# A change to a kernel

A Trainium2 kernel in raw Bass. Each change is traced through the code before it is run; then its result is given, and at the end why.

## The inputs

From the reference program:

~~~python
kernel_name = 'mk_prb_d4_jaxref_r8_f64f32'
~~~

The reference program's inputs, by name, type and shape:

~~~text
L0_attn_x: float32 [8, 512, 128]
L0_attn_Wqkv: float32 [128, 384]
L0_attn_Wproj: float32 [128, 128]
L0_attn_bproj: float32 [128]
L0_attn_q_scale: float32 [8]
L0_attn_k_scale: float32 [8]
L0_ffn_gate_w: float32 [10, 128]
L0_ffn_gate_b: float32 [10]
L0_ffn_expert_w: float32 [8, 128, 128]
L0_ffn_expert_b: float32 [8, 128]
L1_attn_Wq: float32 [64, 128]
L1_attn_bq: float32 [64]
L1_attn_Wk: float32 [64, 128]
L1_attn_bk: float32 [64]
L1_attn_Wv: float32 [64, 128]
L1_attn_bv: float32 [64]
L1_attn_decay: float32 [64]
L1_attn_Wo: float32 [128, 64]
L1_attn_bo: float32 [128]
L1_ffn_gate_w: float32 [8, 128]
L1_ffn_w1: float32 [8, 128, 128]
L1_ffn_w2: float32 [8, 128, 128]
L2_attn_Wq: float32 [512, 128]
L2_attn_Wk: float32 [512, 128]
L2_attn_Wv: float32 [1024, 128]
L2_ffn_w1_w: float32 [512, 128]
L2_ffn_w1_s: float32 [512]
L2_ffn_w2_w: float32 [512, 128]
L2_ffn_w2_s: float32 [512]
L2_ffn_h1_w: float32 [512, 512]
L2_ffn_h1_s: float32 [512]
L2_ffn_h2_w: float32 [512, 512]
L2_ffn_h2_s: float32 [512]
L2_ffn_w3_w: float32 [128, 512]
L2_ffn_w3_s: float32 [128]
L3_attn_xw: float32 [128]
L3_attn_rW: float32 [128, 128]
L3_attn_kW: float32 [128, 128]
L3_attn_vW: float32 [128, 128]
L3_attn_gW: float32 [128, 128]
L3_attn_r_la: float32 [64, 128]
L3_attn_r_lb: float32 [128, 64]
L3_attn_r_ll: float32 [128]
L3_attn_k_la: float32 [64, 128]
L3_attn_k_lb: float32 [128, 64]
L3_attn_k_ll: float32 [128]
L3_attn_v_la: float32 [64, 128]
L3_attn_v_lb: float32 [128, 64]
L3_attn_v_ll: float32 [128]
L3_attn_g_la: float32 [64, 128]
L3_attn_g_lb: float32 [128, 64]
L3_attn_g_ll: float32 [128]
L3_attn_d_la: float32 [64, 128]
L3_attn_d_lb: float32 [128, 64]
L3_attn_d_ll: float32 [128]
L3_attn_ln_w: float32 [8]
L3_attn_ln_b: float32 [8]
L3_attn_oW: float32 [128, 128]
L3_attn_init_state: float32 [16, 8, 8]
L3_attn_u: float32 [128]
L3_ffn_W1: float32 [512, 128]
L3_ffn_b1: float32 [512]
L3_ffn_W2: float32 [128, 512]
L3_ffn_b2: float32 [128]
~~~

## The kernel

This version passes the check below. Parts that the changes do not touch are left out, as marked.

~~~python
from contextlib import ExitStack
import numpy as np
import concourse.bass as bass
from concourse import mybir
F32 = mybir.dt.float32
BF16 = mybir.dt.bfloat16
ALU = mybir.AluOpType
ACT = mybir.ActivationFunctionType
AX_X = mybir.AxisListType.X
B, T, D = 8, 512, 128
NTOK = B * T
P = 128
NBLK = T // P
NT = NTOK // P
EPS = 1e-5
H0, HD0 = 16, 8
E0, E0_TRUE = 10, 8
# ... lines 18 to 71 left out
def packed(v):
# ... lines 73 to 76 left out
    first = {
# ... lines 78 to 137 left out
    return [common, first, second, third, third_whole, fourth]
# ... lines 139 to 152 left out
def layer_norm(nc, ctx, sh, xc, ps, x_loaded=None):
# ... lines 154 to 157 left out
    def ahead(eng, n, first, second, between=None):
        for b in range(n):
            first(b)
        if between:
            between(eng)
        with eng.Fori(0, B - n) as b:
            first(b + n)
# ... lines 165 to 167 left out
    def tensor(pe):
        def mean(b):
# ... lines 170 to 179 left out
        ahead(pe, 3, mean, variance, between)
# ... lines 181 to 183 left out
            nc.vector.tensor_tensor(xc[:, at(b)], x[:, at(b)], ps[:, b, :], ALU.subtract).then_inc(centred, 1)
        def scale(b):
            dve.wait_ge(rstd_done, b + 1)
            nc.vector.tensor_tensor(xn[:, at(b)], xc[:, at(b)], xn[:, at(b)], ALU.mult).then_inc(normed, 1)
        ahead(dve, 4, centre, scale)
    def scalar(act):
        def square(b):
            act.wait_ge(centred, b + 1)
            nc.scalar.activation(xn[:, at(b)], xc[:, at(b)], ACT.Square).then_inc(squared, 1)
        def rstd(b):
            act.wait_ge(var_done, b + 1)
            nc.scalar.activation(xn[:, at(b)], ps[:, b, :], ACT.Ln, bias=sh["eps"][:, 0:1])
            act.drain()
            nc.scalar.activation(xn[:, at(b)], xn[:, at(b)], ACT.Exp, scale=-0.5).then_inc(rstd_done, 1)
        act.wait_ge(sh["eps_set"], 2)
        ahead(act, 2, square, rstd)
    return tensor, vector, scalar, normed
def gate_logits(nc, xn, gate, ps, n, tiles):
    for t in tiles:
        last = nc.tensor.matmul(ps[:, t * n:(t + 1) * n], xn[:, t * P:(t + 1) * P], gate, start=True, stop=True)
    return last
def over(a, n):
    return a.unsqueeze(2).broadcast_to([a.shape[0], a.shape[1], n])
def probabilities(nc, dve, lg, stat, exped_in, exped, n):
    nc.vector.reduce_max(stat[:, 0:NT], lg[:, :, :], AX_X)
    dve.drain()
    nc.vector.tensor_tensor(lg[:, :, :], lg[:, :, :], over(stat[:, 0:NT], n), ALU.subtract).then_inc(exped_in, 1)
    dve.wait_ge(exped, 1)
    nc.vector.reduce_sum(stat[:, 0:NT], lg[:, :, :], AX_X)
    dve.drain()
    nc.vector.reciprocal(stat[:, NT:2 * NT], stat[:, 0:NT])
    dve.drain()
    nc.vector.tensor_tensor(lg[:, :, :], lg[:, :, :], over(stat[:, NT:2 * NT], n), ALU.mult)
    dve.drain()
def precedence(nc, dve, p, first, n):
    for e in range(n):
        for others, before in ((slice(0, e), ALU.is_ge), (slice(e, n), ALU.is_gt)):
            count = others.stop - others.start
            if count:
                nc.vector.tensor_tensor(first[:, :, e, others], p[:, :, others], over(p[:, :, e], count), before)
    dve.drain()
AHEAD1 = 5
VARIANCES_AHEAD1 = 3
SCALED_AHEAD1 = 1
def slot0(use):
    return ring_order0().index(use) % RING0
def centre_bank1(b):
    first, second, last = (2 * slot0(("centre1", n)) for n in range(3))
    return [first, first + 1, second, last, last + 1, BANK_Y0, first, first + 1][b]
def variance_bank1(b):
    return BANK_O0 if b % 2 else 2 * slot0(("centre1", 1)) + 1
SETS = H0
LAG = 2
# ... lines 237 to 247 stand in the diff
            if s in (0, 1):
                order.append(("rep", b, 2 + s))
            if s == 2 and b + 1 < B:
                order.append(("qk", b + 1))
            if s == 3 and b > 0:
                order.append(("nd", b - 1))
            if s == 5 and b + 1 < B:
                order.append(("v", b + 1))
            if s == 7 and b + 1 < B:
                order.append(("ms", b + 1))
            if s in (14, 15) and b + 1 < B:
                order.append(("rep", b + 1, s - 14))
    return order + [("nd", B - 1)] + [("centre1", n) for n in range(3)]
def layer0_mix(nc, sh):
    x, xn, w = sh["x"], sh["xn"], sh["w"][0]
    turn_of = {use: n for n, use in enumerate(ring_order0())}
    with ExitStack() as ctx:
        sb = lambda name, shape, dt=F32: ctx.enter_context(nc.sbuf_tensor(name, shape, dt))
        sem = lambda name: ctx.enter_context(nc.semaphore(name))
        stacks = {"q": [sb(f"q_stack{i}", [P, 4, T]) for i in range(2)],
                  "k": [sb(f"k_stack{i}", [P, 4, T]) for i in range(2)]}
        sel = sb("sel", [P, 4, P])
        v = [sb(f"v{i}", [P, NBLK, H0, 32]) for i in range(2)]
        probs = [sb(f"probs0_{i}", [P, 4, T]) for i in range(3)]
        qk, sq, inv = sb("qk", [P, 2, T]), sb("sq", [P, 2, T]), sb("inv", [P, 2, T])
        high, low = sb("qk_high", [P, 2, T]), sb("qk_low", [P, 2, T])
        o_sb = sb("o_sb", [P, 4, T])
        nd, rden, on = sb("nd", [P, 2, T]), sb("rden", [P, T]), sb("on", [P, T])
        cwb = sb("cwb", [P, E0_TRUE, T])
        cwT = sb("cwT", [E0_TRUE, T])
        xe = sb("xe", [P, 3, T])
        lg, rank = sh["logits0"], sb("rank0", [P, NT, E0])
        first = cwb[:, :, :].rearrange("p e t -> p (e t)")[:, 0:NT * E0 * E0].rearrange("p (t e f) -> p t e f", t=NT, e=E0)
        stat, cw, cw_rows = sb("stat0", [P, 3 * NT]), sb("cw0", [P, NT, E0_TRUE]), sb("cw_rows0", [P, 2, P])
        bound = sb("bound", [P, 12])
        ps_ring = sh["ps01"][:, 0:2 * RING0, :].rearrange("p (r k) t -> p r k t", k=2)
        ps_o, ps_y = (sh["ps01"][:, n, :] for n in (BANK_O0, BANK_Y0))
        ring_done = [sem(f"ring0_done{i}") for i in range(RING0)]
        ring_read = [sem(f"ring0_read{i}") for i in range(RING0)]
        padded = sem("padded")
        sel_ready = sem("sel_ready")
        bound_ready = sem("bound_ready")
        squared, inv_ready = sem("squared"), sem("inv_ready")
        scaled = sem("scaled")
        split_ready = sem("split_ready")
        pv_done = sem("pv_done")
        o_copied, on_ready = sem("o_copied"), sem("on_ready")
        xe_ready, xe_used = sem("xe_ready"), sem("xe_used")
        y_done, x_added = sem("y_done"), sem("x_added")
        cw_loaded, biased = sem("cw_loaded"), sem("biased")
        route_pe, route_dve, exp_out, cw_stored = (sem(n) for n in ("route_pe", "route_dve", "exp_out", "cw_stored"))
        LOGITS, TURNED = 1, 2
        EXP_IN, COMBINED, ROWS = 1, 2, 3
# ... lines 301 to 304 left out
        taken_order = ("first s0", "first r0", "first s1", "first r1", "first s2", "first r2", "first s3", "first s4", "first r3", "first r4",
# ... lines 306 to 327 left out
        def _(sp):
# ... lines 329 to 333 left out
            sp.wait_ge(route_dve, ROWS)
            to = sh["cw_dram"].rearrange("e (k t p) -> k t e p", k=2, p=P)
            for k in range(2):
                sp.dma_start(to[k], cw_rows[:, k, :]).then_inc(cw_stored, 16)
            sp.wait_ge(cw_stored, 32)
            for b in range(B):
                if b:
                    sp.wait_ge(xe_ready, b * E0_TRUE)
                    sp.wait_ge(biased, b)
                here = sh["cw_dram"][:, at(b)]
                sp.dma_start(cwb[:, :, :], here.unsqueeze(0).broadcast_to([P, E0_TRUE, T])).then_inc(cw_loaded, 16)
                sp.dma_start(cwT[:, :], here).then_inc(cw_loaded, 16)
        @block.gpsimd
        def _(pool):
            for i in range(2):
                nc.gpsimd.memset(v[i][:, :, :, 9:32], 0.0).then_inc(padded, 1)
                nc.gpsimd.memset(v[i][:, :, :, 8:9], 1.0).then_inc(padded, 1)
            for b in range(B):
                was_read(pool, ("qk", b))
                nc.gpsimd.tensor_tensor(sq[:, :, :], qk[:, :, :], qk[:, :, :], ALU.mult).then_inc(squared, 1)
        @block.scalar
        def _(act):
            nc.scalar.preload_act_table_set("natural_log_exp_and_others")
            def first_rms(n):
                ps, read = filled(act, ("ms", 0))
                half = inv[:, n, :]
                taken = nc.scalar.activation(half, ps[:, n, :], ACT.Ln, bias=bound[:, 8:9])
                if n == 1:
                    taken.then_inc(read, 1)
                act.drain()
                nc.scalar.activation(half, half, ACT.Exp, scale=0.5)
                act.drain()
                nc.scalar.activation(half, half, ACT.Ln, bias=bound[:, 9:10])
                act.drain()
                nc.scalar.activation(half, half, ACT.Exp, scale=-1.0).then_inc(inv_ready, 1)
            def rms(b, step):
                if step == 0:
                    ps, read = filled(act, ("ms", b))
                    act.wait_ge(scaled, b)
                    nc.scalar.activation(inv[:, :, :], ps, ACT.Ln, bias=bound[:, 8:9]).then_inc(read, 1)
                elif step == 1:
                    nc.scalar.activation(inv[:, :, :], inv[:, :, :], ACT.Exp, scale=0.5)
                elif step == 2:
                    nc.scalar.activation(inv[:, :, :], inv[:, :, :], ACT.Ln, bias=bound[:, 9:10])
                else:
                    nc.scalar.activation(inv[:, :, :], inv[:, :, :], ACT.Exp, scale=-1.0).then_inc(inv_ready, 2)
                act.drain()
            def first_square(g):
                act.wait_ge(norm0_dve, norm0_order.index(f"c{g}") + 1)
                nc.scalar.activation(of_group(xn, g), centred_group(g), ACT.Square).then_inc(norm_taken, 1)
            def first_root(g):
                ps, read = filled(act, ("var", g))
                root = of_group(xn, g)
                nc.scalar.activation(root, ps[:, 0:len(GROUPS0[g]), :], ACT.Ln, bias=sh["eps"][:, 0:1]).then_inc(read, 1)
                act.drain()
                nc.scalar.activation(root, root, ACT.Exp, scale=-0.5).then_inc(norm_taken, 1)
            act.wait_ge(sh["eps_set"], 2)
# ... lines 391 to 400 stand in the diff
            for b in range(B):
                for s in range(SETS):
                    n = b * SETS + s
                    if n >= 3:
                        act.wait_ge(pv_done, n - 2)
                    if n == 1:
                        act.wait_ge(norm0_dve, len(norm0_order))
                    if n == ROUTED_AT:
                        act.wait_ge(route_dve, EXP_IN)
                        nc.scalar.activation(lg[:, :, :], lg[:, :, :], ACT.Exp).then_inc(exp_out, 1)
                    for half in range(2):
                        ps, read = filled(act, ("s", b, s, half))
                        nc.scalar.activation(probs[n % 3][:, 2 * half:2 * half + 2, :], ps, ACT.Exp,
                                             scale=float(HD0) ** -0.5).then_inc(read, 1)
                    if b + 1 < B and 7 <= s < 11:
                        rms(b + 1, s - 7)
            def square1(b):
                act.wait_ge(norm1_done, done_order.index(f"c{b}") + 1)
                nc.scalar.activation(xn[:, at(b)], bank1(centre_bank1(b)), ACT.Square).then_inc(norm_taken, 1)
            def rstd1(b):
                act.wait_ge(norm1_done, done_order.index(f"v{b}") + 1)
                nc.scalar.activation(xn[:, at(b)], bank1(variance_bank1(b)), ACT.Ln, bias=sh["eps"][:, 0:1]).then_inc(norm_taken, 1)
                act.drain()
                nc.scalar.activation(xn[:, at(b)], xn[:, at(b)], ACT.Exp, scale=-0.5).then_inc(norm_taken, 1)
            square1(0)
            for b in range(1, AHEAD1):
                square1(b)
                if b <= VARIANCES_AHEAD1:
                    rstd1(b - 1)
        @block.vector
        def _(dve):
            def bounds():
                nc.vector.tensor_tensor(bound[:, 0:8], w["qs_row"], w["ks_row"], ALU.mult)
                dve.drain()
                nc.vector.scalar_tensor_tensor(bound[:, 0:8], bound[:, 0:8], -1.0, bound[:, 0:8], ALU.mult, ALU.max)
                dve.drain()
                nc.vector.reduce_max(bound[:, 8:9], bound[:, 0:8], AX_X)
                dve.drain()
                nc.vector.tensor_scalar(bound[:, 11:12], w["shift_row"], bound[:, 8:9], -BOUND0, ALU.mult, ALU.mult)
                nc.vector.tensor_copy(bound[:, 10:11], w["shift_row"])
                dve.drain()
                nc.vector.memset(bound[:, 8:9], 2.0 ** -63)
                nc.vector.memset(bound[:, 9:10], 1e-8).then_inc(bound_ready, 1)
            def take_qk(b):
                ps, read = filled(dve, ("qk", b))
                nc.vector.tensor_copy(qk[:, :, :], ps).then_inc(read, 1)
            def take_v(b):
                ps, read = filled(dve, ("v", b))
                if b > 1:
                    dve.wait_ge(pv_done, (b - 1) * SETS)
                nc.vector.tensor_copy(v[b % 2][:, :, :, 0:8], ps[:, 0, :].rearrange("p (m h c) -> p m h c", m=NBLK, c=8)
                                      ).then_inc(read, 1)
            def first_scale_qk(n, scale):
# ... lines 454 to 470 left out
            def take_rep(b, i):
                name, n = ("q", "k")[i % 2], i // 2
                ps, read = filled(dve, ("rep", b, i))
                nc.vector.tensor_scalar(single(stacks[name][b % 2][:, 2 * n:2 * n + 2, :]), ps,
                                        bound[:, 10 + i % 2:11 + i % 2], None, ALU.add).then_inc(read, 1)
            def copy_o(b, g):
                dve.wait_ge(pv_done, b * SETS + 4 * g + 4)
                if b:
                    filled(dve, ("nd", b - 1))
                nc.vector.tensor_copy(o_sb[:, g, :], ps_o[:, :]).then_inc(o_copied, 1)
            def weigh(b, e):
                n = b * E0_TRUE + e
                if e == 0:
                    dve.wait_ge(cw_loaded, b * 32 + 32)
                if n >= 3:
                    dve.wait_ge(xe_used, n - 2)
                nc.vector.tensor_tensor(xe[:, n % 3, :], xn[:, at(b)], cwb[:, e, :], ALU.mult).then_inc(xe_ready, 1)
# ... lines 488 to 497 left out
                nc.vector.tensor_tensor(on[:, part], nd[:, 0, part], rden[:, part], ALU.mult).then_inc(on_ready, 1)
            def add(b):
                dve.wait_ge(y_done, b + 1)
                nc.vector.scalar_tensor_tensor(x[:, at(b)], ps_y[:, :], w["bproj0"], x[:, at(b)],
                                               ALU.add, ALU.add).then_inc(x_added, 1)
            def route_start():
                dve.wait_ge(route_pe, LOGITS)
                nc.vector.tensor_tensor(lg[:, :, :], ps_y[:, 0:NT * E0].rearrange("p (t e) -> p t e", e=E0),
                                        w["gate0_b"].unsqueeze(1).broadcast_to([P, NT, E0]), ALU.add)
                dve.drain()
                nc.vector.reduce_max(stat[:, 0:NT], lg[:, :, :], AX_X)
                dve.drain()
                nc.vector.tensor_tensor(lg[:, :, :], lg[:, :, :], over(stat[:, 0:NT], E0), ALU.subtract).then_inc(route_dve, 1)
            def route_probs():
                dve.wait_ge(exp_out, 1)
                nc.vector.reduce_sum(stat[:, 0:NT], lg[:, :, :], AX_X)
                dve.drain()
                nc.vector.reciprocal(stat[:, NT:2 * NT], stat[:, 0:NT])
                dve.drain()
                nc.vector.tensor_tensor(lg[:, :, :], lg[:, :, :], over(stat[:, NT:2 * NT], E0), ALU.mult)
                dve.drain()
            def route():
                nc.vector.reduce_sum(rank[:, :, :], first[:, :, :, :], AX_X)
                dve.drain()
                nc.vector.tensor_scalar(rank[:, :, :], rank[:, :, :], 1.5, None, ALU.is_lt)
                dve.drain()
                nc.vector.tensor_tensor(cw[:, :, :], lg[:, :, 0:E0_TRUE], rank[:, :, 0:E0_TRUE], ALU.mult)
                dve.drain()
                nc.vector.reduce_sum(stat[:, 0:NT], cw[:, :, :], AX_X)
                dve.drain()
                nc.vector.tensor_scalar(stat[:, NT:2 * NT], stat[:, 0:NT], 0.0, None, ALU.is_le)
                dve.drain()
                nc.vector.tensor_tensor(stat[:, 0:NT], stat[:, 0:NT], stat[:, NT:2 * NT], ALU.add)
                dve.drain()
                nc.vector.reciprocal(stat[:, 2 * NT:3 * NT], stat[:, 0:NT])
                dve.drain()
                nc.vector.tensor_tensor(cw[:, :, :], cw[:, :, :], over(stat[:, 2 * NT:3 * NT], E0_TRUE),
                                        ALU.mult).then_inc(route_dve, 1)
            def store_rows():
                dve.wait_ge(route_pe, TURNED)
                nc.vector.tensor_copy(cw_rows[:, :, :], ps_y[:, 0:2 * P].rearrange("p (k c) -> p k c", k=2)).then_inc(route_dve, 1)
            def first_centre(g):
                ps, read = filled(dve, ("mean", g))
                nc.vector.tensor_tensor(centred_group(g), of_group(x, g), ps[:, 0:len(GROUPS0[g]), :], ALU.subtract).then_inc(read, 1)
                dve.drain()
                dve.sem_inc(norm0_dve, 1)
            def first_scale(g):
                dve.wait_ge(norm_taken, taken_order.index(f"first r{g}") + 1)
                nc.vector.tensor_tensor(of_group(xn, g), centred_group(g), of_group(xn, g), ALU.mult).then_inc(norm0_dve, 1)
            nc.vector.memset(sh["eps"][:, 0:1], EPS).then_inc(sh["eps_set"], 1)
            nc.vector.memset(sh["eps"][:, 1:2], 1.0).then_inc(sh["eps_set"], 1)
            first_centre(0)
            first_centre(1)
            first_scale(0)
# ... lines 552 to 559 stand in the diff
            nc.vector.tensor_copy(single(sel[:, :, :]), w["select"].rearrange("p (s c) -> p s c", c=P)).then_inc(sel_ready, 1)
            first_centre(4)
            first_scale_qk(0, "qs_col")
            first_scale_qk(1, "ks_col")
            take_rep(0, 0)
            take_rep(0, 1)
            first_scale(3)
# ... lines 567 to 590 stand in the diff
                    weigh(b, 1)
                    add(b - 1)
                    weigh(b, 2)
                    copy_o(b, 1)
                    weigh(b, 3)
# ... lines 596 to 617 stand in the diff
            divide(B - 1, 0)
            divide(B - 1, 1)
            for b in range(SCALED_AHEAD1):
                dve.wait_ge(norm_taken, taken_order.index(f"r{b}") + 1)
                nc.vector.tensor_tensor(xn[:, at(b)], bank1(centre_bank1(b)), xn[:, at(b)], ALU.mult)
            add(B - 1)
        @block.tensor
        def _(pe):
            def project(b, n):
                ps, done = empty(pe, ("qk", b))
                if b == 0 and n == 0:
                    pe.wait_ge(sh["w_loaded"][0], 16)
                last = nc.tensor.matmul(ps[:, n, :], w["wq0" if n == 0 else "wk0"], xn[:, at(b)], start=True, stop=True)
                if n == 1:
                    last.then_inc(done, 1)
            def project_v(b):
                ps, done = empty(pe, ("v", b))
                for m in range(NBLK):
                    last = nc.tensor.matmul(ps[:, 0, m * P:(m + 1) * P], xn[:, b * T + m * P:b * T + (m + 1) * P], w["wv0"],
                                            start=True, stop=True)
                last.then_inc(done, 1)
            def mean_square(b, n):
                ps, done = empty(pe, ("ms", b))
                pe.wait_ge(squared, b + 1)
                last = nc.tensor.matmul(ps[:, n, :], sh["common"]["mean_head"], sq[:, n, :], start=True, stop=True)
                if n == 1:
                    last.then_inc(done, 1)
            def replicate(b, i):
                n, pair = i % 2, i // 2
                ps, done = empty(pe, ("rep", b, i))
                pe.wait_ge(split_ready, 2 * b + 1 + n)
                for part, of in enumerate((high, low)):
                    for k in range(2):
                        rows = slice(32 * (2 * pair + k), 32 * (2 * pair + k) + 32)
                        last = nc.tensor.matmul(ps[:, k, :], single(sel[rows, 2 * n + part, :]), single(of[rows, n, :]),
                                                start=(part == 0), stop=(part == 1))
                last.then_inc(done, 1)
            def scores(b, s, half):
                g, m = s // 4, s % 4
                ps, done = empty(pe, ("s", b, s, half))
                if half == 0 and m == 0 and g in (0, 2):
                    was_read(pe, ("rep", b, g))
                    was_read(pe, ("rep", b, g + 1))
                for k in range(2):
                    rows = slice(32 * (2 * half + k), 32 * (2 * half + k) + 32)
                    last = nc.tensor.matmul(ps[:, k, :], single(stacks["k"][b % 2][rows, g, m * P:(m + 1) * P]),
                                            single(stacks["q"][b % 2][rows, g, :]), start=True, stop=True)
                last.then_inc(done, 1)
            def times_v(n):
                b, s = n // SETS, n % SETS
                g, m = s // 4, s % 4
                was_read(pe, ("s", b, s, 0))
                was_read(pe, ("s", b, s, 1))
                if m == 0:
# ... lines 672 to 686 left out
            def expert(b, e):
                if e == 0 and b:
                    pe.wait_ge(x_added, b)
                n = b * E0_TRUE + e
                pe.wait_ge(xe_ready, n + 1)
                nc.tensor.matmul(ps_y[:, :], w["expert0"][:, e * P:(e + 1) * P], xe[:, n % 3, :],
                                 start=(e == 0), stop=False).then_inc(xe_used, 1)
            def expert_bias(b):
                pe.wait_ge(cw_loaded, b * 32 + 32)
                nc.tensor.matmul(ps_y[:, :], w["expert0_b"][0:E0_TRUE, :], cwT[:, :], start=False, stop=False).then_inc(biased, 1)
            def output(b):
                pe.wait_ge(on_ready, 2 * b + 2)
                nc.tensor.matmul(ps_y[:, :], w["wproj0"], on[:, :], start=False, stop=True).then_inc(y_done, 1)
            def centre1(b):
                empty(pe, ("centre1", (0, 0, 1, 2, 2)[b]))
                pe.wait_ge(x_added, b + 1)
                nc.tensor.matmul(bank1(centre_bank1(b)), sh["common"]["centre_all"], x[:, at(b)], start=True, stop=True).then_inc(norm1_done, 1)
            def square_mean1(b):
                pe.wait_ge(norm_taken, taken_order.index(f"c{b}") + 1)
                if b > 1:
                    pe.wait_ge(norm_taken, taken_order.index(f"v{b - 2}") + 1)
                elif b:
                    pe.wait_ge(o_copied, B * 4)
                nc.tensor.matmul(bank1(variance_bank1(b)), sh["common"]["mean_all"], xn[:, at(b)], start=True, stop=True).then_inc(norm1_done, 1)
            def turn_cw():
                pe.wait_ge(route_dve, COMBINED)
                for k in range(2):
                    last = nc.tensor.transpose(ps_y[:, k * P:(k + 1) * P],
                                               cw[:, :, :].rearrange("p (k t) e -> p k (t e)", k=2)[:, k, :],
                                               sh["common"]["ident"])
                last.then_inc(route_pe, 1)
            def first_mean(g):
                ps, done = empty(pe, ("mean", g))
                for n, b in enumerate(GROUPS0[g]):
                    if b in (0, B // 2):
                        pe.wait_ge(sh["x_loaded"][b // (B // 2)], 16)
                    last = nc.tensor.matmul(ps[:, n, :], sh["common"]["mean_all"], x[:, at(b)], start=True, stop=True)
                last.then_inc(done, 1)
            def first_variance(g):
                ps, done = empty(pe, ("var", g))
                pe.wait_ge(norm_taken, taken_order.index(f"first s{g}") + 1)
                for n, b in enumerate(GROUPS0[g]):
                    last = nc.tensor.matmul(ps[:, n, :], sh["common"]["mean_all"], xn[:, at(b)], start=True, stop=True)
                last.then_inc(done, 1)
            def normed(g):
                pe.wait_ge(norm0_dve, norm0_order.index(f"x{g}") + 1)
            def logits(g):
                normed(g)
                return gate_logits(nc, xn, w["gate0"], ps_y, E0, range(GROUPS0[g][0] * NBLK, (GROUPS0[g][-1] + 1) * NBLK))
            pe.wait_ge(sh["common_loaded"], 16)
            first_mean(0)
            first_mean(1)
            first_variance(0)
            first_mean(2)
            first_variance(1)
            normed(0)
            project(0, 0)
            project(0, 1)
# ... lines 745 to 762 stand in the diff
                    scores(b, s, 0)
# ... lines 764 to 778 stand in the diff
                        if s == 2:
                            project(b + 1, 0)
                            project(b + 1, 1)
                        if s == 5:
                            project_v(b + 1)
                        if s == 7:
                            mean_square(b + 1, 0)
                            mean_square(b + 1, 1)
                        if s in (14, 15):
                            replicate(b + 1, s - 14)
# ... lines 789 to 800 stand in the diff
                        times_v(n)
            for n in range(B * SETS - LAG, B * SETS):
                times_v(n)
            centre1(0)
            place(B - 1, 0)
            place(B - 1, 1)
            centre1(1)
            square_mean1(0)
            centre1(2)
            square_mean1(1)
            centre1(3)
            square_mean1(2)
            output(B - 1)
            centre1(4)
WAYS1 = 8
HS1 = 4
LEAD1 = 6
HALF1, FIRST1 = 4, 2
UP_SPLIT = 4
PIECES = 16
SCORES_MOVED = 32
CENTRE2, SQUARE2, VARIANCE2, ROOT2, SCALE2 = 42, 44, 48, 50, 52
STEPS1 = 9
BANK_LOGITS = centre_bank1(2)
BANK_COUNT, BANK_QV, BANK_K, BANK_KT, BANK_VT, BANK_A, BANK_S = (n for n in range(8) if n != BANK_LOGITS)
BANK_O, BANK_TURN = BANK_LOGITS, BANK_COUNT
def layer1_route_and_attend(nc, sh):
    x, xn, w = sh["x"], sh["xn"], sh["w"][1]
    with ExitStack() as ctx:
        sb = lambda name, shape, dt=F32: ctx.enter_context(nc.sbuf_tensor(name, shape, dt))
        sem = lambda name: ctx.enter_context(nc.semaphore(name))
        pr = sb("n1_prob", [P, NT, E1])
        first = sb("n1_first", [P, NT, E1, E1])
        tie = sb("n1_tie", [P, NT, E1, E1])[:, :, :, :]
        rank = sb("n1_rank", [P, NT, E1])
        mass = sb("n1_mass", [P, NT, E1])
        stat = sb("n1_stat", [P, 3 * NT])
        prk = sb("n1_prk", [P, 2, E1, 16])
        rkk = sb("n1_rkk", [P, 2, E1, 16])
        prT = sb("n1_prT", [P, 2 * P])
        rkT = sb("n1_rkT", [P, 2 * P])
        ge, eq = (a[:, :, :, :].rearrange("p k e g -> p (k e g)") for a in (prk, rkk))
        cum = sh["score_rows"]
        ones = mass[:, :, :].rearrange("p t e -> p (t e)")
        s = sb("n1_small", [P, 5])
        compared = first[:, :, :, :].rearrange("p t e f -> p (t e f)")
        thr, moves, above, last_tie, unused = (s[:, i:i + 1] for i in range(5))
        cand, cnt, passed = (sb(f"n1_{n}", [P, WAYS1 - 1]) for n in ("cand", "count", "passed"))
        lnd, lnd_row = sb("lnd", [P, 1]), sb("lnd_row", [P, DS])
        d_o, d_v = sb("d_o", [P, C1]), sb("d_v", [P, DS])
        d_later = sb("d_later", [P, NC1 - 1, DS])
        qv, k = sb("qv1", [P, 2, T]), sb("k1", [DS, 2, T])
        kv = sb("kv1", [P, 2, NBLK, 2 * DS])
        later = [sb(f"later1_{m}", [P, NC1 - 1 - 2 * m, DS]) for m in range(NBLK)]
# ... lines 855 to 879 left out
        def _(pe):
# ... lines 881 to 912 left out
            def outputs(b):
# ... lines 914 to 919 left out
                for first in range(NBLK // 2):
                    for half in range(2):
                        m = first + half * NBLK // 2
                        nc.tensor.matmul(ps[half * DS:(half + 1) * DS, BANK_O, first * P:(first + 1) * P], kv[:, b % 2, m, DS:2 * DS],
                                         inside[:, b % 2, m, :], start=True, stop=False)
                    for c in range(2 * first, 2 * first + 2):
# ... lines 926 to 955 left out
            def logits(b):
                if b == 0:
                    pe.wait_ge(sh["w_loaded"][1], 16)
                pe.wait_ge(normed, max(b, 2) - SCALED_AHEAD1 + 1)
                return gate_logits(nc, xn, w["gate1"], ps[:, BANK_LOGITS, :], E1, range(b * NBLK, (b + 1) * NBLK))
# ... lines 961 to 966 left out
            logits(0)
            square_mean(6)
            logits(1)
            square_mean(7)
            for b in range(2, B):
                last = logits(b)
# ... lines 973 to 1092 left out
        def _(dve):
# ... lines 1094 to 1102 left out
            precedence(nc, dve, pr, first, E1)
            nc.vector.reduce_sum(rank[:, :, :], first[:, :, :, :], AX_X)
            nc.vector.tensor_tensor(tie, first[:, :, :, :],
# ... lines 1106 to 1152 left out
def layer1_experts(nc, sh):
    x, xn, w = sh["x"], sh["xn"], sh["w"][1]
    with ExitStack() as ctx:
# ... lines 1156 to 1176 left out
        def _(sp):
            sp.wait_ge(sh["moved"], 16)
            for half in range(2 * B):
                if half >= 3:
                    sp.wait_ge(hs_ready, (half - 2) * HALF1)
                first = HALF1 * (half % 2)
                for e, done in ((0, first_loaded), (FIRST1, score_loaded[0])) if half == 0 else ((0, score_loaded[half % 3]),):
                    end = FIRST1 if done is first_loaded else HALF1
                    rows = sh["score_dram"][first + e:first + end, at(half // 2)]
# ... lines 1186 to 1233 left out
        def _(dve):
            def weigh(b, e):
                n = b * E1 + e
                half, i = n // HALF1, n % HALF1
                if n == 0:
                    dve.wait_ge(first_loaded, SCORES_MOVED)
                elif i == 0 or n == FIRST1:
                    dve.wait_ge(score_loaded[half % 3], 16 * (half // 3 + 1))
                dve.wait_ge(h_ready, n + 1)
                if n >= 3:
                    dve.wait_ge(down_done, n - 2)
                nc.vector.tensor_tensor(hs[:, n % 3, :], h[:, n % HS1, :], score[half % 3][:, i, :], ALU.mult).then_inc(hs_ready, 1)
# ... lines 1246 to 1252 left out
            for b in range(B):
                for e in range(E1):
                    weigh(b, e)
# ... lines 1256 to 1325 left out
def ring_order2():
    order = []
    for b in range(B):
# ... lines 1329 to 1332 left out
        if b + 1 < B:
            order.append(("mean", b + 1))
        for p in range(PAIRS):
            for s in range(HALVES):
# ... lines 1337 to 1344 left out
                if b + 1 < B and s == 2 and p == 1:
                    order.append(("var", b + 1))
# ... lines 1347 to 1357 left out
        last = nc.tensor.matmul(out, single(lhsT), single(rhs), start=(start and n == 0), stop=(stop and n == 2))
    return last
def layer2_mix(nc, sh):
# ... lines 1361 to 1364 left out
    with ExitStack() as ctx:
# ... lines 1366 to 1453 left out
        def _(act):
# ... lines 1455 to 1457 left out
            def rstd(b):
                ps, read = filled(act, ("var", b))
# ... lines 1460 to 1473 left out
            def take_v(b, m):
                ps, read = filled(act, ("v", b, m))
                nc.scalar.activation(v[:, m, :, 0:D], ps.rearrange("p a (h d) -> p (a h) d", d=D), ACT.Copy).then_inc(read, 1)
# ... lines 1477 to 1491 left out
            for b in range(B):
                for t in range(FT):
                    tanh(b, t)
                    take_high(b, "qk"[t % 2], t // 2)
                    take_v(b, t)
# ... lines 1497 to 1512 left out
        def _(dve):
            def centre(b):
                ps, read = filled(dve, ("mean", b))
# ... lines 1516 to 1627 left out
        def _(pe):
            def weight(name, first, n=P):
                return wh[name][:, first:first + n], wl[name][:, first:first + n]
            def average(b, name, of):
                ps, done = empty(pe, (name, b))
                if name == "var":
# ... lines 1634 to 1744 left out
            for b in range(B):
# ... lines 1746 to 1766 left out
                if b + 1 < B:
                    average(b + 1, "mean", x[:, at(b + 1)])
                for p in range(PAIRS):
                    for s in range(HALVES):
# ... lines 1771 to 1780 left out
                        if b + 1 < B and s == 2:
                            if p == 1:
                                average(b + 1, "var", sq[:, :])
# ... lines 1784 to 1789 left out
def ring_order3():
    order = []
    for a, b, c in turns3():
        at_turn = [("v_0", b), ("v_1", b), ("la_rk", a), ("la_vg", a), ("la_d", a), ("u", b), ("var", c), ("v_2", b), ("lb_d", a),
# ... lines 1794 to 1797 left out
def layer3_mix(nc, sh):
# ... lines 1799 to 1801 left out
    with ExitStack() as ctx:
# ... lines 1803 to 1936 left out
        def _(act):
# ... lines 1938 to 1941 left out
            def rms(c):
                nc.scalar.preload_act_table_set("natural_log_exp_and_others")
                ps, read = filled(act, ("var", c))
# ... lines 1945 to 1971 left out
            def take_v(a):
                ps, read = filled(act, ("v", a))
                if a:
                    act.wait_ge(vu_ready, a)
                nc.scalar.activation(v[:, :], ps, ACT.Copy).then_inc(read, 1)
                act.drain()
                act.sem_inc(v_ready, 1)
# ... lines 1979 to 1984 left out
            for a, b, c in turns3():
# ... lines 1986 to 2001 left out
                if a is not None:
                    nc.scalar.activation(single(xn_high[:, a % 2, :]), xn[:, at(a)], ACT.Copy).then_inc(rk_ready, 1)
                    take_v(a)
        @block.vector
        def _(dve):
# ... lines 2007 to 2063 left out
            def bounds():
                dve.wait_ge(scale_step, SCALED)
                nc.vector.tensor_scalar(bound[:, 0:2], ps_y[:, 0:2], 1.0 / FF, 1e-8, ALU.mult, ALU.max)
                dve.drain()
                nc.vector.tensor_scalar(bound[:, 2:4], bound[:, 0:2], 0.5, None, ALU.mult)
                nc.vector.tensor_scalar(bound[:, 4:6], bound[:, 0:2], -0.5, None, ALU.mult)
                dve.drain()
                dve.sem_inc(scale_step, 1)
            dve.wait_ge(sh["w_loaded"][4], 16)
            for a, b, c in turns3():
# ... lines 2074 to 2088 left out
                if a == 0:
                    bounds()
# ... lines 2091 to 2117 left out
        def _(pe):
# ... lines 2119 to 2161 left out
            for a, b, c in turns3():
# ... lines 2163 to 2176 left out
                if c is not None:
                    pe.wait_ge(squared, c + 1)
                    multiply(("var", c), (mean_head, sq[:, :]))
# ... lines 2180 to 2239 left out
def program(nc, x_dram, packs_dram, packs_width, out):
    with ExitStack() as top:
        sem = lambda name: top.enter_context(nc.semaphore(name))
        sb = lambda ctx, name, shape: ctx.enter_context(nc.sbuf_tensor(name, shape, F32))
        sh = {
# ... lines 2245 to 2247 left out
            "cw_dram": nc.dram_tensor("combine_by_expert", (E0_TRUE, NTOK), F32, kind="Internal").ap(),
# ... lines 2249 to 2258 left out
        with ExitStack() as ctx:
            sh["w"][0] = pack(ctx, 1)
            sh["logits0"] = ctx.enter_context(nc.sbuf_tensor("logits0", [P, NT, E0], F32))
# ... lines 2262 to 2298 left out
~~~

## The check

Each version is built for the chip and then run in the instruction-level simulator with its race detector on. The run must end, and the outputs must be finite and agree with the reference within bounds. A version can fail by a data race, a semaphore race, a deadlock, NaN or inf, wrong values, a read of memory that it has not written, or a refusal by the build. The simulator fills memory that was never written with NaN and refuses most reads of bytes that still belong to an earlier tile.

## Change 1, to the kernel above

~~~diff
--- before.py
+++ after.py
@@ -237,11 +237,11 @@
 BANK_O0, BANK_Y0 = 6, 7
 BOUND0 = float(HD0)
 RING0 = 3
-ROUTED_AT = 3
+ROUTED_AT = 5
 GROUPS0 = ((0,), (1,), (2, 3), (4, 5), (6, 7))
 def ring_order0():
     order = [("mean", 0), ("mean", 1), ("var", 0), ("mean", 2), ("var", 1), ("qk", 0), ("mean", 3), ("var", 2), ("v", 0),
-             ("mean", 4), ("ms", 0), ("var", 3), ("var", 4), ("rep", 0, 0), ("rep", 0, 1)]
+             ("ms", 0), ("mean", 4), ("var", 3), ("rep", 0, 0), ("rep", 0, 1), ("var", 4)]
     for b in range(B):
         for s in range(SETS):
             order += [("s", b, s, 0), ("s", b, s, 1)]
@@ -391,10 +391,10 @@
             for g in range(3):
                 first_square(g)
                 first_root(g)
-            first_square(3)
             act.wait_ge(bound_ready, 1)
             first_rms(0)
             first_rms(1)
+            first_square(3)
             first_square(4)
             first_root(3)
             first_root(4)
@@ -552,8 +552,8 @@
             first_centre(2)
             first_scale(1)
             dve.wait_ge(sh["w_loaded"][0], 16)
+            bounds()
             take_qk(0)
-            bounds()
             first_centre(3)
             first_scale(2)
             take_v(0)
@@ -567,24 +567,35 @@
             first_scale(4)
             for b in range(B):
                 follows = b + 1 < B
+                if b == 1:
+                    weigh(0, 0)
+                    weigh(0, 1)
                 take_rep(b, 2)
+                if b == 1:
+                    weigh(0, 2)
                 take_rep(b, 3)
-                if b == 0:
-                    route_start()
-                    route_probs()
-                    precedence(nc, dve, lg, first, E0)
+                if b == 1:
+                    weigh(0, 3)
                 if b:
                     copy_o(b - 1, 3)
+                if b == 1:
+                    weigh(0, 4)
+                    weigh(0, 5)
                 if follows:
                     take_qk(b + 1)
                 if b == 0:
-                    route()
+                    route_start()
                 if b:
                     take_nd(b - 1)
                     divide(b - 1, 0)
                     divide(b - 1, 1)
+                if b == 1:
+                    weigh(0, 6)
+                    weigh(0, 7)
+                if b == 0:
+                    take_v(b + 1)
                 copy_o(b, 0)
-                if follows:
+                if b and follows:
                     take_v(b + 1)
                 if b:
                     weigh(b, 0)
@@ -596,22 +607,19 @@
                     weigh(b, 4)
                     weigh(b, 5)
                 else:
+                    route_probs()
+                    precedence(nc, dve, lg, first, E0)
+                    route()
+                    copy_o(b, 1)
                     store_rows()
-                    copy_o(b, 1)
                 if follows:
                     scale_qk(b + 1)
-                if b == 0:
-                    weigh(b, 0)
-                    weigh(b, 1)
-                    weigh(b, 2)
                 copy_o(b, 2)
-                for e in range(6 if b else 3, E0_TRUE):
-                    if b == 0 and e == 5:
-                        take_rep(b + 1, 0)
-                    weigh(b, e)
-                if b and follows:
+                if b:
+                    weigh(b, 6)
+                    weigh(b, 7)
+                if follows:
                     take_rep(b + 1, 0)
-                if follows:
                     take_rep(b + 1, 1)
             copy_o(B - 1, 3)
             take_nd(B - 1)
@@ -745,18 +753,18 @@
             first_mean(3)
             first_variance(2)
             project_v(0)
+            mean_square(0, 0)
+            mean_square(0, 1)
             first_mean(4)
             logits(0)
-            mean_square(0, 0)
-            mean_square(0, 1)
             logits(1)
             first_variance(3)
             logits(2)
-            first_variance(4)
             pe.wait_ge(sel_ready, 1)
             pe.wait_ge(padded, 4)
             replicate(0, 0)
             replicate(0, 1)
+            first_variance(4)
             for b in range(B):
                 follows = b + 1 < B
                 for s in range(SETS):
@@ -764,15 +772,22 @@
                     scores(b, s, 1)
                     if s in (0, 1):
                         replicate(b, 2 + s)
-                        if b == 0:
-                            last = logits(3 + s)
-                            if s == 1:
-                                last.then_inc(route_pe, 1)
-                    if s == 6 and b == 0:
+                    if b == 0 and s in (1, 2):
+                        last = logits(2 + s)
+                        if s == 2:
+                            last.then_inc(route_pe, 1)
+                    if b == 0 and s == 11:
                         turn_cw()
                     if b and s == 3:
                         place(b - 1, 0)
                         place(b - 1, 1)
+                    if b == 1 and s < 5:
+                        if s == 0:
+                            pe.wait_ge(route_dve, ROWS)
+                        for e in ((0, 1), (2, 3), (4, 5), (6,), (7,))[s]:
+                            expert(0, e)
+                        if s == 4:
+                            expert_bias(0)
                     if b and s == 6:
                         output(b - 1)
                     if follows:
@@ -789,12 +804,7 @@
                     if b:
                         if s >= 8:
                             expert(b, s - 8)
-                    elif s >= 13:
-                        if s == 13:
-                            pe.wait_ge(route_dve, ROWS)
-                        for e in ((0, 1), (2, 3, 4), (5, 6, 7))[s - 13]:
-                            expert(b, e)
-                    if s == 15:
+                    if b and s == 15:
                         expert_bias(b)
                     n = b * SETS + s - LAG
                     if n >= 0:
~~~

### Trace

1. The hunks, in order.
 - `ROUTED_AT` goes 3 to 5. `ring_order0` puts `ms 0` before `mean 4`, and `var 4` after both reps.
 - ACT: `first_square(3)` moves behind `first_rms(1)` (xn, `norm_taken`).
 - DVE prologue: `bounds()` moves ahead of `take_qk(0)` (`bound`, `bound_ready`).
 - DVE loop: the routing pieces move later inside b=0. `take_v(1)` moves before `copy_o(0, 0)`. All eight `weigh(0, e)` move into b=1 (xe, cwb, `xe_ready`).
 - DVE tail of an iteration: route, `copy_o(0, 1)`, `store_rows`, `scale_qk`, `copy_o(0, 2)`, the two `take_rep`.
 - PE prologue: follows the new ring order.
 - PE loop: `logits(3)`, `logits(4)` at s=1, 2; `turn_cw` at s=11; experts of b=0 at b=1, s=0..4, and its bias at s=4.

2. Does the PE prologue use the ring in the listed order? The order is mean0 0, mean1 1, var0 2, mean2 3, var1 4, qk0 5, mean3 6, var2 7, v0 8, ms0 9, mean4 10, var3 11, rep00 12, rep01 13, var4 14, then s000 15. PE now issues `project_v(0)`, two `mean_square`, `first_mean(4)`, `first_variance(3)`, two `replicate`, `first_variance(4)`, `scores`. It matches. The list still has 15 leading entries, so the `slot0` values of centre1, and `BANK_LOGITS` with them, do not change.

3. Can the prologue lock? With three slots, each use needs the read of the use three before.
 - ms0 needs mean3 read by DVE, and `squared` from Pool after `take_qk(0)`. Both precede any DVE wait on ms0.
 - mean4 needs var2, read in `first_root(2)` before `first_rms`.
 - var3 needs v0 read and "first s3". ACT reaches s3 after `first_rms`, whose ms0 PE issued earlier, and `bound_ready` comes from DVE before `take_qk(0)`.
 - rep00 needs ms0 read and `split_ready`. DVE's `first_centre(4)` ahead of it needs mean4, already issued.
 - rep01 needs mean4 read.
 - var4 needs var3 read in `first_root(3)`, behind `first_square(4)`, whose centre is done.
 - s000 needs rep00, which `take_rep(0, 0)` reads before `first_scale(3)`.
 No cycle arises.

4. Do the ordinal semaphores still fit? `taken_order` begins s0, r0, s1, r1, s2, r2, s3, s4, r3, r4. ACT still increments in exactly that order, because the rms pair does not touch `norm_taken`. The DVE centre/scale sequence c0 c1 x0 c2 x1 c3 x2 c4 x3 x4 is also as before. `norm0_order` itself is left out, but its producer order is unaltered.

5. Moving `bounds()`: it reads only `w` and `bound`, after `w_loaded[0]`, and its internal drains travel with it. Its last memset increments `bound_ready` before `first_rms` reads `bound[:, 8:10]`. Later `take_rep` reads columns 10 and 11, written before a drain inside `bounds()`. Closed.

6. Routing in b=0. PE does logits 3 at s=1 and 4 at s=2, then `project(1, ...)`. `normed(3)` and `normed(4)` depend on DVE scales that precede its loop. DVE does rep02, rep03, `take_qk(1)`, `route_start`. The qk1 entry is ring index 23 and needs index 20, rep03, already read by DVE. ACT stops at n=5 for `route_dve >= 1`; everything DVE needs for it is issued by PE at s=2, needing only ACT reads up to n=1. ACT then increments `exp_out`. No lock.

7. Is `take_v(1)` before `copy_o(0, 0)` a cycle? PE at s=5 issues `project_v(1)`, then `times_v(3)`, giving `pv_done` 4. DVE takes v first, then copies O. PE's next reuse of `ps_o` is `times_v(4)` at s=6. The body of its wait is left out, but the copy does not depend on anything after s=5. The write goes to `v[1][..., 0:8]`, disjoint from Pool's padding in 8:32.

8. Then `route_probs`, `precedence`, `route` bring `route_dve` to 2 with no new PE input. `first` covers 32*100 = 3200 floats of cwb's 4096, and SP writes cwb only after ROWS. `precedence` ends in a drain before `route` reads `first`. `copy_o(0, 1)` needs `pv_done` 8, from `times_v(7)` at s=9. PE at s=10 runs `times_v(8)`; even if it waits for that copy, the copy does not wait for s=11. `turn_cw` at s=11 finds 2, `store_rows` gives 3. `scale_qk(1)` follows, needing ACT's rms at s=7..10. `replicate(1, 0)` at s=14 needs the split. `copy_o(0, 2)` needs `pv_done` 12, from `times_v(11)` at s=13. No cycle.

9. Bank Y0: the logits are read by `route_start` before `route_dve` reaches 2, so `turn_cw` overwrites safely. `store_rows` completes at 3, and PE waits `route_dve >= ROWS` at b=1, s=0 before `expert(0, 0)` with start=True. The removed s=13 wait is thus replaced. Experts 0..7, bias, `output(0)` at s=6 form one accumulation; no other write to Y0 falls between them.

10. The new b=1 interleave, xe slots n%3.
 - s=0: experts 0, 1 need `xe_ready` 2; DVE weighs 0, 1 first, on `cw_loaded` 32, which SP supplies after 3.
 - s=1: rep13 is issued before experts 2, 3. DVE does rep12, weigh 2, rep13, weigh 3 (`xe_used` 1).
 - `times_v(15)` closes s=1, so `pv_done` is 16 and `copy_o(0, 3)` runs; weighs 4, 5 need `xe_used` 2, 3. Experts 4, 5 at s=2 precede project(2), as the weighs precede `take_qk(2)`.
 - s=3: `place(0, ...)` comes before expert 6; DVE does `take_qk(2)`, `take_nd(0)`, divides, then weighs 6, 7 on `xe_used` 4, 5.
 - s=4: expert 7 and bias; `biased` becomes 1.
 Every wait is met.

11. Handover to b=1: SP refills cwb and cwT only on `xe_ready` 8 and `biased` 1, so cwb's readers and cwT's reader are finished. `weigh(1, 0)` waits `cw_loaded` 64. `add(0)` waits `y_done` 1 from s=6, before `expert(1, 0)` at s=8 waits `x_added` 1. The two DMAs share `cw_loaded`, but each consumer waits for the full pair and the next pair is issued only afterwards. The Trainium skill's DMA page warns that two DMAs in flight on one semaphore can meet an intermediate count; the waits at 32 and 64 are full totals.

12. `copy_o(1, 0)` overwrites `o_sb[:, 0, :]` only after `filled(nd 0)`, from s=3, and `pv_done` 20 from s=5. `take_v(2)` then follows, before s170 could need its slot. For b=7, `if b and follows` skips `take_v`; b from 2 to 7 keep the old order of weighs and experts.

13. Nothing failed. The riskiest new access is `expert(0, 0)` restarting bank Y0 in b=1 while the routing rows might still be read. `pe.wait_ge(route_dve, ROWS)` closes it. Left-out helper bodies are the remaining uncertainty; the forecast is a pass.

Verdict before the run: it passes the check (chance of passing: 88 in 100).

### Result

The version passed the check. It also gave the right result on a Trainium2 chip.

## Why change 1 passed

A near version deadlocked:

~~~text
DeadlockException: Deadlock detected!
simulate(): machine quiescent with 21 timeline(s) still parked — deadlock:
  core 0 I-101: parked on SemWait { wait: SyncWait { sync_type: semaphore, id: 115, ant_name: Some("ring0_read2"), wait_mode: sem_ge_imm, wait_value: Some(21), wait_reg: None }, receive_overhead_ns: 35 }
  core 0 I-1046: parked on SemWait { wait: SyncWait { sync_type: semaphore, id: 123, ant_name: Some("pv_done"), wait_mode: sem_ge_imm, wait_value: Some(16), wait_reg: None }, receive_overhead_ns: 7 }
[cut]
~~~

From that version to this one:

~~~diff
--- before.py
+++ after.py
@@ -575,13 +575,13 @@
                     weigh(0, 2)
                 take_rep(b, 3)
+                if b == 1:
+                    weigh(0, 3)
                 if b:
                     copy_o(b - 1, 3)
                 if b == 1:
-                    weigh(0, 3)
                     weigh(0, 4)
+                    weigh(0, 5)
                 if follows:
                     take_qk(b + 1)
-                if b == 1:
-                    weigh(0, 5)
                 if b == 0:
                     route_start()
~~~

The easiest place to break was the b=1 interleave of weighs and experts. PE at s=1 issues `expert(0, 2)`, `expert(0, 3)`, then `times_v(15)`. `copy_o(0, 3)` waits for `pv_done` 0 + 12 + 4 = 16, which `times_v(15)` supplies. Expert 3 waits for `xe_ready` 4, so `weigh(0, 3)` must precede `copy_o(b - 1, 3)` on DVE. It now does.

The near version had that weigh behind the copy. DVE held `pv_done` for 16, PE likely held `xe_ready` for 4, and neither could go on. The message prints a parked `pv_done` wait with value 16. It does not name the engine, and by the code ACT at n=18 waits for the same value. Its `ring0_read2` wait of 21 is the read of ("qk", 2), ring index 62, slot 2. That is likely Pool's `was_read` before squaring, a consequence, since `take_qk(2)` stands behind the stuck copy.

The second moved line removes another cycle, hidden behind the first and not run alone. At s=2 PE issues `expert(0, 5)` before `project(b + 1, 0)`, so `weigh(0, 5)` must precede `take_qk(b + 1)`.

The rule comes from the code: each engine block runs in written order, and a wait must not stand ahead of the work its producer needs.

The trace in hindsight. The forecast was right. Step 10 decided it: it sets weigh 3 before `times_v(15)` and `copy_o(0, 3)`, and weighs 4 and 5 before `take_qk(2)`, though it does not say that the opposite orders lock. Step 13 names the `ps_y` restart as riskiest, while the near run shows the weigh order to be the tight place.

The ring indices, `pv_done` values 4, 8, 12, 16 and 20, and `xe_used` counts recount correctly.

Step 4 rested on the left-out `norm0_order`, step 7 on the left-out body of `times_v`, and steps 3 and 8 partly on the left-out scaling helpers. The pass settles for this run that these do not lock.

To carry over. When work is moved between iterations of hand-ordered engine blocks, place each producer on one engine against every wait around it, and check that the other engine does not need that producer before it signals the wait. Here `weigh(0, 3)` against the `pv_done` wait of `copy_o(0, 3)`, and `weigh(0, 5)` against `take_qk(2)`, decide it.
